# A change to a kernel

A Trainium2 kernel in raw Bass. Each change is traced through the code before it is run; then its result is given, and at the end why.

## The inputs

From the reference program:

~~~python
kernel_name = 'mk_seq_preln_d2_jaxref_r4_1acac3'
~~~

The reference program's inputs, by name, type and shape:

~~~text
L0_attn_x: float32 [4, 2048, 256]
L0_attn_ln1_w: float32 [256]
L0_attn_mu_r: float32 [256]
L0_attn_mu_k: float32 [256]
L0_attn_mu_v: float32 [256]
L0_attn_mu_w: float32 [256]
L0_attn_mu_g: float32 [256]
L0_attn_Wr: float32 [256, 256]
L0_attn_Wk: float32 [256, 256]
L0_attn_Wv: float32 [256, 256]
L0_attn_Wg: float32 [256, 256]
L0_attn_Wo: float32 [256, 256]
L0_attn_w0: float32 [256]
L0_attn_wA: float32 [256, 64]
L0_attn_wB: float32 [64, 256]
L0_attn_u: float32 [16, 16]
L0_attn_gn_w: float32 [16, 16]
L0_attn_gn_b: float32 [16, 16]
L0_attn_ln2_w: float32 [256]
L0_attn_ffn_w1: float32 [256, 1024]
L0_attn_ffn_w2: float32 [1024, 256]
L0_ffn_shared_up: float32 [2, 128, 256]
L0_ffn_shared_down: float32 [2, 256, 128]
L0_ffn_routed_up: float32 [16, 128, 256]
L0_ffn_routed_down: float32 [16, 256, 128]
L0_ffn_router_w: float32 [16, 256]
L1_attn_W_in: float32 [1024, 256]
L1_attn_W_conv: float32 [512, 1, 4]
L1_attn_b_conv: float32 [512]
L1_attn_W_x: float32 [32, 512]
L1_attn_W_dt: float32 [512, 512]
L1_attn_b_dt: float32 [512]
L1_attn_W_out: float32 [256, 512]
L1_attn_A_log: float32 [512, 16]
L1_attn_D: float32 [512]
L1_ffn_router_w0: float32 [256, 32]
L1_ffn_wg0: float32 [32, 256, 128]
L1_ffn_wu0: float32 [32, 256, 128]
L1_ffn_wd0: float32 [32, 128, 256]
L1_ffn_router_w1: float32 [256, 32]
L1_ffn_wg1: float32 [32, 256, 128]
L1_ffn_wu1: float32 [32, 256, 128]
L1_ffn_wd1: float32 [32, 128, 256]
~~~

## The kernel

This version passes the check below. Parts that the changes do not touch are left out, as marked.

~~~python
from contextlib import ExitStack
import concourse.bass as bass
from concourse import mybir
P = 128
ALU = mybir.AluOpType
ACT = mybir.ActivationFunctionType
F32 = mybir.dt.float32
EPS_LN = 1e-5
EPS_RMS = 1e-6
EPS_GN = 1e-5
LANE_STEP = 8192
A_COLS = ("mu_r", "mu_k", "mu_v", "mu_w", "mu_g", "ln1_w", "ln2_w", "w0", "u")
A_COLS_BY_VALUE = ("gn_w", "gn_b")
class Mark:
    def __init__(self, lane, ordinal, body):
        self.lane, self.ordinal, self.body = lane, ordinal, body
class Lane:
    def __init__(self, nc, engine, name, stack):
        self.engine = engine
        self.sem = stack.enter_context(nc.semaphore(name))
        self.pause = stack.enter_context(nc.semaphore(name + "_pause"))
        self.base, self.count, self.waited, self.body, self.last = 0, 0, {}, 0, None
    def begin(self, base, body):
        self.base, self.count, self.waited, self.body = base, 0, {}, body
    def mark(self, instruction):
        self.count += 1
        instruction.then_inc(self.sem, 1)
        self.last = Mark(self, self.count, self.body)
        return self.last
    def after(self, *marks):
        for m in marks:
            if m is None or m.body != self.body or self.waited.get(m.lane, 0) >= m.ordinal:
                continue
            self.waited[m.lane] = m.ordinal
            self.engine.wait_ge(m.lane.sem, m.lane.base + m.ordinal)
    def after_alone(self, *marks):
        self.after(*marks)
        self.engine.sem_inc(self.pause, 1)
    def finish(self):
        assert self.count < LANE_STEP
        if self.count:
            self.engine.wait_ge(self.sem, self.base + self.count)
        self.engine.sem_inc(self.sem, LANE_STEP - self.count)
class Lanes:
    def __init__(self, nc, phase, stack):
        self.pe = Lane(nc, nc.tensor, f"{phase}_pe", stack)
        self.act = Lane(nc, nc.scalar, f"{phase}_act", stack)
        self.dve = Lane(nc, nc.vector, f"{phase}_dve", stack)
        self.pool = Lane(nc, nc.gpsimd, f"{phase}_pool", stack)
        self.sp = Lane(nc, nc.sync, f"{phase}_sp", stack)
        self.all = [self.pe, self.act, self.dve, self.pool, self.sp]
        self.bodies = 0
    def begin(self, index):
        self.bodies += 1
        for lane in self.all:
            lane.begin(index * LANE_STEP + 1, self.bodies)
        for lane in self.all:
            for other in self.all:
                if other is not lane:
                    lane.engine.wait_ge(other.sem, other.base)
        self.sp.engine.sem_inc(self.sp.pause, 1)
    def prime(self):
        for lane in self.all:
            lane.engine.sem_inc(lane.sem, 1)
    def finish(self):
        for lane in self.all:
            lane.finish()
    def so_far(self):
        return [lane.last for lane in self.all if lane.last is not None]
class Banks:
    def __init__(self, tensor, first, count):
        self.tensor, self.first, self.count, self.turn = tensor, first, count, 0
        self.freed = [None] * count
    def begin(self):
        self.turn, self.freed = 0, [None] * self.count
    def take(self, lane):
        i = self.turn % self.count
        self.turn += 1
        assert self.freed[i] != "held"
        lane.after(self.freed[i])
        self.freed[i] = "held"
        return i, self.tensor[:, self.first + i, :]
    def claim(self, lane):
        while all(f == "held" for f in self.freed):
            yield
        while self.freed[self.turn % self.count] == "held":
            self.turn += 1
        return self.take(lane)
class Shared:
    def __init__(self, tensor):
        self.tensor, self.readers = tensor, []
    def claim(self, *lanes):
        for lane in lanes:
            lane.after(*self.readers)
        self.readers = []
class Background:
    def __init__(self, *streams):
        self.streams = [[rate, 0.0, list(stages)] for rate, stages in streams]
    def pull(self):
        for stream in self.streams:
            stream[1] += stream[0]
            while stream[1] >= 1 and stream[2]:
                stream[1] -= 1
                self.advance(stream[2])
            stream[1] = min(stream[1], 1.0)
    @staticmethod
    def advance(stages):
        try:
            next(stages[0])
        except StopIteration:
            stages.pop(0)
    def advance_all(self):
        for _, _, stages in self.streams:
            if stages:
                self.advance(stages)
    def drain(self, until=lambda: False):
        while any(stages for _, _, stages in self.streams) and not until():
            self.advance_all()
def abreast(*stages):
    stages = list(stages)
    while stages:
        for stage in list(stages):
            try:
                next(stage)
            except StopIteration:
                stages.remove(stage)
            yield
def load(nc, sem, pairs):
    for dst, src in pairs:
        nc.sync.dma_start(dst, src).then_inc(sem, 16)
    return 16 * len(pairs)
class Columns:
    sent = 0
def matmuls(nc, out, pairs):
    for n, (lhsT, rhs) in enumerate(pairs):
        Columns.sent += 2 * max(P, out.shape[1])
        last = nc.tensor.matmul(out, lhsT, rhs, start=(n == 0), stop=(n == len(pairs) - 1))
    return last
def layer0_phase(nc, psum, consts, I, L, sems, x_in, x_out, second_layer):
    C, D, H, DK, LORA, F = 512, 256, 16, 16, 64, 1024
    E, SH, TOP = 16, 2, 4
    KB, TL, HP, FB = D // P, C // P, P // DK, F // P
    NCH = x_in.shape[0] * x_in.shape[1] // C
    HALF = C // 2
    with ExitStack() as st, ExitStack() as scanning:
        sb = lambda name, shape, dt=F32: st.enter_context(nc.sbuf_tensor("a_" + name, shape, dt))
        brief = lambda name, shape, dt=F32: scanning.enter_context(nc.sbuf_tensor("a_" + name, shape, dt, side="right"))
        sem = lambda name: sems.enter_context(nc.semaphore("a_" + name))
        pe, act, dve, pool, sp = L.pe, L.act, L.dve, L.pool, L.sp
        s_load, s_mid, s_late, s_xa, s_vout, s_gout = sem("load"), sem("mid"), sem("late"), sem("xa"), sem("vout"), sem("gout")
        s_xb, s_store = ([sem(f"{n}{i}") for i in range(2)] for n in ("xb", "store"))
        W = {n: brief(n, [P, KB, D]) for n in ("Wr", "Wk", "Wv", "Wg")}
# ... lines 153 to 161 left out
        col_pack = sb("cols", [P, len(names), KB])
        cols = {n: col_pack[:, i, :] for i, n in enumerate(names)}
        ident, neghalf = consts["ident"], consts["neghalf"]
# ... lines 165 to 168 left out
        NV, NS, NP = 6, 4, 6
        kv, S, prod = brief("kv", [P, NV, C + 1]), brief("S", [P, NS, C + 1]), brief("prod", [P, NP, C])
        v_rows = nc.dram_tensor("v_rows", (2, D, C), F32).ap()
# ... lines 172 to 181 left out
        NHE, NHF, NG = 4, 2, 3
# ... lines 183 to 185 left out
        g_rows = nc.dram_tensor("g_rows", (2, E, C), F32).ap()
# ... lines 187 to 193 left out
        R = {n: sb("router_" + n, w) for n, w in (("peak", [P, TL]), ("total", [P, TL]), ("prob", [P, TL, E]), ("best", [P, TL, 8]), ("chosen", [P, TL, E]))}
# ... lines 195 to 210 left out
        for i in range(2):
            m_first = dve.mark(nc.vector.memset(decay[i][:, :, 0], 1.0))
        dve.engine.wait_ge(s_load, loaded_first)
        dve.after(m_first)
        dve.mark(nc.vector.tensor_scalar(col_pack[:, len(A_COLS):, :], col_pack[:, len(A_COLS):, :], 0.5, None, ALU.mult))
        for lane in (act, pool):
            lane.after(m_set)
        for lane in (act, pe):
            lane.engine.wait_ge(s_load, loaded_first)
        chunk_of = lambda view, c: view[:, c, :, :]
        chunks_out = x_out.rearrange("(c t p) d -> p c t d", p=P, t=TL)
        OB, EB, FD, G = 0, Banks(psum, 2, 2), Banks(psum, 4, 1), Banks(psum, 5, 3)
        flat = lambda ap: ap.rearrange("p a b -> p (a b)")
        m_done, in_small, now, ends = {}, [], [0], []
        def is_done(*names):
            return all(n in m_done for n in names)
        def rest(steps):
            until = now[0] + steps
            for _ in range(3 * steps):
                if now[0] >= until:
                    break
                yield
# ... lines 233 to 248 left out
        def log_root(v, square, eps, m):
            nc.scalar.preload_act_table_set("natural_log_exp_and_others")
            act.after(m)
            m = act.mark(nc.scalar.activation(v[:, :], square, ACT.Ln, bias=eps[:, 0:1]))
            act.after(m)
            return act.mark(nc.scalar.activation(v[:, :], v[:, :], ACT.Exp, scale=-0.5))
        def shifted(i, scale, m):
            dve.after(m)
            return dve.mark(nc.vector.scalar_tensor_tensor(out=shift[i][:, :], in0=mv[i][:, :, 0], scalar=-1.0, in1=scale, op0=ALU.mult, op1=ALU.mult))
        def scaled(dst, src, scale, bias):
            for t in range(TL):
                if t == TL // 2:
                    yield
                if bias is None:
                    m = act.mark(nc.scalar.activation(dst[:, t, :], src[:, t, :], ACT.Copy, scale=scale[:, t:t + 1]))
                else:
                    m = act.mark(nc.scalar.activation(dst[:, t, :], src[:, t, :], ACT.Identity, scale=scale[:, t:t + 1], bias=bias[:, t:t + 1]))
            return m
# ... lines 267 to 284 left out
        def load_xa(c):
            sp.after(m_done.get(("xa free", c - 1)), *(m_done["x1 free", c - 3] if c >= 3 else []))
            nc.sync.dma_start(xa[:, :, :], chunk_of(chunks_in, c)).then_inc(s_xa, 16)
        def load_xb(c):
            slot = c % 2
            if c >= 2:
                sp.engine.wait_ge(s_store[slot], 16 * (c // 2))
            nc.sync.dma_start(xb[slot][:, :, :], chunk_of(chunks_in, c)).then_inc(s_xb[slot], 16)
        def before(c):
            slot = c % 2
            rT, kT, vT = rk[slot][:, 0], rk[slot][:, 1], rv[slot]
# ... lines 296 to 319 left out
            def mixed(n, mu):
                buf = xm[n % 2]
                dve.after(xm_free[n % 2])
                for kb in range(KB):
                    dve.after(m_xx[kb])
                    m = dve.mark(nc.vector.scalar_tensor_tensor(out=buf[:, kb, :], in0=xx[:, kb, :], scalar=cols[mu][:, kb:kb + 1],
                                                                in1=hT[:, kb, 1:C + 1], op0=ALU.mult, op1=ALU.add))
                return buf, m
            def project(n, mu, w, dst, free):
                buf, m_x = mixed(n, mu)
                yield
                for ob in range(KB):
                    i, bank = yield from G.claim(pe)
                    pe.after(m_x)
                    m = xm_free[n % 2] = pe.mark(matmuls(nc, bank, [(w[:, kb, ob * P:(ob + 1) * P], buf[:, kb, :]) for kb in range(KB)]))
                    yield
                    act.after(m, *free)
                    m = G.freed[i] = act.mark(nc.scalar.copy(dst[:, ob, :], bank))
                return m
# ... lines 339 to 554 left out
        def feed_forward_out(c, half, j, sums, m_down):
            yield from rest(1)
            dve.after(m_down, m_done["summed x", c])
            part = flat(xb[c % 2][:, 2 * half:2 * half + 2, :])
            FD.freed[j] = m_done["mid", c, half] = dve.mark(nc.vector.tensor_tensor(part, part, sums, ALU.add))
# ... lines 560 to 632 left out
        def fetch_gate(c, e):
            if e == 0:
                sp.engine.wait_ge(s_gout, 16 * c + 16)
            n = c * E + e
            sp.after(m_done.get(("gate used", n - NG)))
            nc.sync.dma_start(g_rep[:, n % NG, :], g_rows[c % 2, e:e + 1, :].rearrange("a t -> (a t)").partition_broadcast(P)).then_inc(s_grep[n % NG], 16)
        def experts(c):
# ... lines 640 to 644 left out
            NE = SH + E
# ... lines 646 to 683 left out
        def experts_out(c, banks, m_down):
            slot = c % 2
            xb_ = xb[slot]
            yield from rest(2)
            dve.after(m_down, m_done["read x", c])
            for half, (i, bank) in enumerate(banks):
                part = flat(xb_[:, 2 * half:2 * half + 2, :])
                m = EB.freed[i] = dve.mark(nc.vector.tensor_tensor(part, part, bank, ALU.add))
            yield
            sp.after(m)
            nc.sync.dma_start(chunk_of(chunks_out, c), xb_[:, :, :]).then_inc(s_store[slot], 16)
            m_done["out", c] = True
        def block_work(expert_chunk, ff_chunk):
            work = experts(expert_chunk) if expert_chunk is not None else iter(())
            more, fed = True, ff_chunk is None
            while more or not fed:
                if not fed and is_done(("h2T", ff_chunk)):
                    yield from feed_forward(ff_chunk)
                    fed = True
                if more:
                    more = next(work, "end") != "end"
                yield
        steps = KB * DK
        CHAIN_RATE, BEFORE_RATE, NORM_RATE, LEAD = 3, 1.3, 1.5, 3
        PACE = 4800
# ... lines 709 to 715 left out
            def fetch_channel(g, s, c):
                hb, v = divmod(s, DK)
                sp.after(m_scan.get(g - NV))
                at = hb * P + 32 * (v % 4) + 8 * (v // 4)
                rows = v_rows[c % 2, at:at + HP, :]
                nc.sync.dma_start(kv[:, g % NV, 1:C + 1], rows.unsqueeze(1).broadcast_to([HP, DK, C])).then_inc(s_vrep[g % NV], 16)
# ... lines 722 to 798 left out
        def stages(c):
            def prepare():
                main, chain, inputs, ahead = [], [], [], [first] if c == 0 else []
                if c >= 1:
                    main.append(block_work(c - 2 if c >= 2 else None, c - 1))
                    chain.append(attention_out(c - 1))
                    inputs.append(expert_inputs(c - 1))
                if c + 1 < NCH:
                    ahead.append(before(c + 1))
                return main, chain, inputs, ahead, [head_norm(c, 0)]
            return prepare
        last = NCH - 1
        first = before(0)
# ... lines 812 to 816 left out
        left.streams[2][2].append(expert_inputs(last))
        while not is_done(("normed", last, 1)):
            left.advance_all()
        scanning.close()
        def wait_stored(engine, chunks=None):
            for slot in range(2):
                engine.wait_ge(s_store[slot], 16 * (NCH // 2 if chunks is None else len(range(slot, chunks, 2))))
        left.streams[3][2].append(second_layer(wait_stored, [m_done["o free bank", last, kb] for kb in range(KB)]))
        left.drain()
    return EB.freed[0]
def layer1_phase(nc, psum, consts, I, L, sems, Z, route_of, x_in, x_out):
    C, D, E, N, KC = 512, 256, 512, 16, 4
    KB, EB, TL, NCH = D // P, E // P, C // P, x_in.shape[0] // C
    PER_SEQ = 4
    NE, GR, TOP, EX = Z.ne, Z.GROUPS, Z.TOP, Z.EXPERTS
    AX = mybir.AxisListType.X
    with ExitStack() as st, ExitStack() as early:
        sb = lambda name, shape, dt=F32: st.enter_context(nc.sbuf_tensor("c_" + name, shape, dt))
        soon = lambda name, shape, dt=F32: early.enter_context(nc.sbuf_tensor("c_" + name, shape, dt, side="right"))
        sem = lambda name: sems.enter_context(nc.semaphore("c_" + name))
        pe, act, dve, pool, sp = L.pe, L.act, L.dve, L.pool, L.sp
        s_load, s_rest, s_xa, s_xb, s_store, s_bout = (sem(n) for n in ("load", "rest", "xa", "xb", "store", "bout"))
        ident, neghalf, eps = consts["ident"], consts["neghalf"], consts["eps"]
        norm = [None, None]
        small = lambda place, i: {n: place(f"{n}{i}", [P, TL, *w]) for n, w in (("stats", [6]), ("mv", [2]), ("rstd", []), ("shift", []))}
        wait_stored, bank_marks = yield
        dead = L.so_far()
        W_in, W_dt = soon("W_in", [P, KB, 2 * E]), soon("W_dt", [P, EB, E])
        W_B = soon("W_B", [P, EB, N])
        col_pack = soon("cols", [P, EB, N + KC + 3])
        A = col_pack[:, :, 0:N]
        conv_w = col_pack[:, :, N:N + KC]
        b_conv, b_dt, skip = (col_pack[:, :, N + KC + i:N + KC + i + 1] for i in range(3))
        taps, skip_diag = soon("taps", [P, EB, KC, P]), soon("skip_diag", [P, EB, P])
        xs, dt, dtx = ([soon(f"{n}0", [P, EB, C])] for n in ("xs", "dt", "dtx"))
        gate = [soon("gate0", [P, TL, E])]
        xa, xT = soon("xa", [P, TL, D]), soon("xT", [P, KB, C])
        pre, tmp = soon("pre", [P, EB, C + KC - 1]), soon("tmp", [P, 2, C])
        B = tmp[0:N, 1, :]
        norm[0] = small(soon, 0)
        NB = 4
        b_rows = nc.dram_tensor("b_rows", (2, N, C), F32).ap()
        s_brep = [sem(f"brep{i}") for i in range(N // NB)]
        s_sorted = [sem(f"sorted{i}") for i in range(2)]
        NR, NX, DA, ND = 8, 6, 3, 3
# ... lines 862 to 865 left out
        G, YB = Banks(psum, 0, 3), 6
        G.freed = [*bank_marks, "held"]
        per_chunk = 16 * TL * Z.picks
        m_done = {}
        def is_done(*names):
            return all(n in m_done for n in names)
        LAG, POOL_LAG, GAP, SIZES_FROM = 2, 5, 6, 38
        def pause(n):
            for _ in range(n):
                yield
# ... lines 876 to 900 left out
        def transposed(src, dst, blocks, m_src, m_free):
            marks, held = [], []
            for kb in range(blocks + LAG):
                if kb >= LAG:
                    i, bank, m = held[kb - LAG]
                    act.after(m, *m_free)
                    m = G.freed[i] = act.mark(nc.scalar.copy(dst[:, kb - LAG, :], bank))
                    marks.append(m)
                if kb < blocks:
                    i, bank = yield from G.claim(pe)
                    pe.after(m_src)
                    for t in range(TL):
                        m = nc.tensor.transpose(bank[:, t * P:(t + 1) * P], src[:, t, kb * P:(kb + 1) * P], ident[:, :])
                    held.append((i, bank, pe.mark(m)))
                yield
            return marks
        def load_xa(c):
            sp.after(m_done.get(("xa free", c - 1)))
            nc.sync.dma_start(xa[:, :, :], chunk_of(chunks_in, c)).then_inc(s_xa, 16)
        def load_xb(c):
            if c >= 1:
                sp.engine.wait_ge(s_store, c * 16)
                sp.after(m_done["xb free", c - 1])
            nc.sync.dma_start(xb[:, :, :], chunk_of(chunks_in, c)).then_inc(s_xb, 16)
        def opening():
            sp.after(*dead)
            loaded = load(nc, s_load, [(W_in[:, :, :], I["c_W_in"]), (col_pack[:, :, :], I["c_cols"]), (W_B[:, :, :], I["c_W_B"]), (W_dt[:, :, :], I["c_W_dt"])])
            wait_stored(sp.engine, 2)
            load_xa(0)
            yield from pause(12)
            act.engine.wait_ge(s_load, loaded)
            m = act.mark(nc.scalar.activation(A, A, ACT.Exp))
            yield
            dve.engine.wait_ge(s_load, loaded)
            dve.after(m)
            dve.mark(nc.vector.tensor_scalar(A, A, -1.0, None, ALU.mult))
            for e in range(EB):
                for j in range(KC):
                    dve.mark(nc.vector.tensor_scalar(taps[:, e, j, :], ident[:, :], conv_w[:, e, j:j + 1], None, ALU.mult))
                m = dve.mark(nc.vector.tensor_scalar(skip_diag[:, e, :], ident[:, :], skip[:, e, :], None, ALU.mult))
                yield
            pe.engine.wait_ge(s_load, loaded)
            pe.after(m)
            yield from prepare(0)
            yield from main(0)
            yield from abreast(sizes(0, 4), prepare(1))
        def prepare(c):
            dve.engine.wait_ge(s_xa, c * 16 + 16)
            m = yield from normalise(xa, xa, norm[0], (), ())
            yield
            marks = yield from transposed(xa, xT, KB, m, [m_done.get(("xT free", c - 1))])
            m_done["xa free", c] = marks[-1]
            if c + 1 < NCH:
                load_xa(c + 1)
            m_done["xT", c] = marks
        def main(c):
# ... lines 957 to 973 left out
            def inner(e0):
# ... lines 975 to 999 left out
                for e, i, bank, m in held:
                    act.after(m, *scanned)
                    m_xs[e] = G.freed[i] = act.mark(nc.scalar.activation(xs_[:, e, :], bank, ACT.Silu, bias=b_conv[:, e, :]))
            for e0 in range(0, EB, 2):
                yield from inner(e0)
                yield
# ... lines 1006 to 1008 left out
            def gates(t0):
                held = []
                for t in (t0, t0 + 1):
                    i, bank = yield from G.claim(pe)
                    pe.after(*marks)
                    m = pe.mark(matmuls(nc, bank, [(xT[:, kb, t * P:(t + 1) * P], W_in[:, kb, E:2 * E]) for kb in range(KB)]))
                    held.append((t, i, bank, m))
                    yield
                yield
                for t, i, bank, m in held:
                    act.after(m, *y_marks)
                    m_gate[t] = G.freed[i] = act.mark(nc.scalar.activation(gate_[:, t, :], bank, ACT.Silu))
                m_done["xT free", c] = m
            yield from gates(0)
            i, bank = yield from G.claim(pe)
            pe.after(*m_xs.values())
            m = pe.mark(matmuls(nc, bank[0:N, :], [(W_B[:, e, :], xs_[:, e, :]) for e in range(EB)]))
            yield from pause(LAG)
            while c >= 1 and not is_done(("dt", c - 1, EB - 1)):
                yield
            act.after(m, m_done.get(("tmp free", 1)))
            m = G.freed[i] = act.mark(nc.scalar.copy(B, bank[0:N, :]))
            sp.after(m)
            nc.sync.dma_start(b_rows[slot], B).then_inc(s_bout, 16)
            m_done["stored", c] = True
            yield from gates(2)
            m_done["gate", c] = m_gate[TL - 1]
            m_done["xs", c] = list(m_xs.values())
        def sizes(c, gap=GAP):
            slot = c % 2
            xs_, dt_, dtx_ = xs[slot], dt[slot], dtx[slot]
            scanned = m_done.get(("scanned", c - 2), [])
            def step_size(e):
                i, bank = yield from G.claim(pe)
                pe.after(*m_done["xs", c])
                for k in range(EB):
                    m = nc.tensor.matmul(bank, W_dt[:, k, e * P:(e + 1) * P], xs_[:, k, :], start=(k == 0), stop=(k == EB - 1))
                    if k < EB - 1:
                        yield
                m = pe.mark(m)
                yield from pause(LAG + 1)
                act.after(m, *scanned, m_done.get(("tmp free", e % 2)))
                if e == 1:
                    act.engine.wait_ge(s_bout, c * 16 + 16)
                act.mark(nc.scalar.activation(tmp[:, e % 2, :], bank, ACT.Abs, bias=b_dt[:, e, :]))
                m = m_z = act.mark(nc.scalar.activation(bank, bank, ACT.Identity, bias=b_dt[:, e, :]))
                yield
                act.after(m)
                m = act.mark(nc.scalar.activation(tmp[:, e % 2, :], tmp[:, e % 2, :], ACT.Exp, scale=-1.0))
                act.after(m)
                m = act.mark(nc.scalar.activation(tmp[:, e % 2, :], tmp[:, e % 2, :], ACT.Ln, bias=1.0))
                yield from pause(LAG)
                dve.after(m, m_z)
                dve.after(*scanned)
                m = m_done["tmp free", e % 2] = dve.mark(nc.vector.scalar_tensor_tensor(
                    out=bank, in0=bank, scalar=0.0, in1=tmp[:, e % 2, :], op0=ALU.max, op1=ALU.add))
                yield
                dve.after(m, *scanned)
                m = m_done["dtx", c, e] = dve.mark(nc.vector.tensor_tensor(dtx_[:, e, :], bank, xs_[:, e, :], ALU.mult))
                yield
                act.after(m, *scanned)
                G.freed[i] = m_done["dt", c, e] = act.mark(nc.scalar.copy(dt_[:, e, :], bank))
            yield
            nc.scalar.preload_act_table_set("natural_log_exp_and_others")
            yield from staggered([step_size(e) for e in range(EB)], gap)
        def staggered(stages, gap):
            running, k = [], 0
            while stages or running:
                if stages and k % gap == 0:
                    running.append(stages.pop(0))
                k += 1
                for stage in list(running):
                    if next(stage, "end") == "end":
                        running.remove(stage)
                yield
        def after_scan(c):
# ... lines 1085 to 1123 left out
            yield
            marks = yield from transposed(xn_, yT, KB, m_xn, [])
            m_done["xn free", c] = marks[-1]
            yield
            pe.after(*marks)
            weights = route.weights[:, c * TL:(c + 1) * TL, :].rearrange("p t (g k) -> p (t g) k", g=GR)
            m = yield from router(nc, L, G, yT, W_router, R, iota, weights, GR, EX, TOP, LAG)
            chosen = R["chosen"][:, :, :].rearrange("p (t g) e -> p t (g e)", t=TL)
            dve.after(m_xn)
            if c < 2:
                dve.mark(nc.vector.tensor_scalar(xn_[:, :, D], token_row[:, :], float(c * C * TOP), None, ALU.add))
            ahead = route.ahead
            dve.after(m, m_done.get("ahead"))
            m = dve.mark(nc.vector.tensor_copy(ahead[:, 0, :], ahead[:, TL, :]))
            for t in range(TL):
                dve.after(m)
                m = dve.mark(nc.vector.tensor_tensor(ahead[:, t + 1, :], ahead[:, t, :], chosen[:, t, :], ALU.add))
            m_done["ahead"] = m
            yield from pause(LAG)
            i, bank = yield from G.claim(pe)
            pe.after(m)
            ranks = bank[:, 0:TL * NE]
            if c == NCH - 1:
                j, counts = yield from G.claim(pe)
                m_all = pe.mark(matmuls(nc, counts[:, 0:NE], [(ones[:, :], ahead[:, TL, :])]))
            pairs = [(tri[:, :], R["chosen"][:, :, :].rearrange("p r e -> p (r e)")), (ones[:, :], ahead[:, 0:TL, :].rearrange("p t e -> p (t e)"))]
            if c < NCH - 1:
                pairs.append((ones[0:1, :], route.room[0:1, :].unsqueeze(1).broadcast_to([1, TL, NE])))
            m_rank = m_done["yT free", c] = pe.mark(matmuls(nc, ranks, pairs))
            yield from pause(LAG)
            dve.after(m_rank)
            if c == NCH - 1:
                dve.after(m_all)
                m = G.freed[j] = dve.mark(nc.vector.tensor_scalar(over[:, :], counts[:, 0:NE], float(Z.room), None, ALU.is_gt))
                dve.after(m)
                for g in range(GR):
                    mine = slice(g * EX, (g + 1) * EX)
                    m = dve.mark(nc.vector.tensor_tensor_scan(route.to_annex[:, mine], ones[:, 0:EX], over[:, mine], 0.0, ALU.mult, ALU.add))
                dve.after(m)
                m = dve.mark(nc.vector.tensor_scalar(route.to_annex[:, :], route.to_annex[:, :], float(Z.annex), float(Z.annexes - Z.room - Z.annex), ALU.mult, ALU.add))
# ... lines 1164 to 1167 left out
                moved = R["prob"][:, :, :].rearrange("p (t g) e -> p t (g e)", t=TL)
                in_bank = ranks.rearrange("p (t e) -> p t e", t=TL)
                dve.after(m)
                m = dve.mark(nc.vector.tensor_scalar(moved, in_bank, float(Z.room), None, ALU.is_ge))
# ... lines 1172 to 1188 left out
        def sort_rows(c):
# ... lines 1190 to 1197 left out
            for k in range(TOP):
                if k:
                    yield from pause(POOL_LAG)
                    pool.engine.wait_ge(s_sorted[c % 2], c // 2 * per_chunk + per_chunk // TOP)
                    pool.after_alone(pool.mark(nc.gpsimd.tensor_tensor(route.xn[c % 2][:, :, D], route.xn[c % 2][:, :, D], ones[:, 0:TL], ALU.add)))
                for t in range(TL):
                    for g in range(GR):
# ... lines 1205 to 1208 left out
                        yield
            m_done["sorted", c] = True
        steps = EB * N
        AFTER_RATE, MAIN_RATE, SORT_RATE, AHEAD = 1.2, 0.8, 0.4, 2
        def fetch_rows(c, k, m):
            if k == 0:
                sp.engine.wait_ge(s_bout, c * 16 + 16)
            sp.after(m)
            nc.sync.dma_start(Brep[:, k * NB:(k + 1) * NB, :], b_rows[c % 2, k * NB:(k + 1) * NB, :].partition_broadcast(P)).then_inc(s_brep[k], 16)
        def scans():
            m_da, m_dbx, m_scan, m_sum, m_kept = ({} for _ in range(5))
            total = NCH * steps
            background = Background((AFTER_RATE, []), (MAIN_RATE, []), (SORT_RATE, []), (1.0, []), (1.0, []))
            after, ahead, sort, due, next_in = (stream[2] for stream in background.streams)
            def begin_sizes(c):
                if not is_done(("sizes", c)):
                    m_done["sizes", c] = True
                    due.append(sizes(c))
                    if c + 1 < NCH:
                        next_in.append(prepare(c + 1))
            m_done["sizes", 0] = True
            for k in range(N // NB):
                fetch_rows(0, k, None)
# ... lines 1232 to 1304 left out
            after.append(after_scan(NCH - 1))
            sort.append(sort_rows(NCH - 1))
            background.drain()
            return marks
        last_bank = yield opening()
        G.freed[2] = last_bank
# ... lines 1311 to 1314 left out
        route = route_of()
        tri, ones = route.tri, route.ones
        W_out, W_router, iota = sb("W_out", [P, EB, D]), sb("W_router", [P, KB, NE]), sb("iota", [P, 32])
        token_row, two_chunks = sb("token_row", [P, TL]), sb("two_chunks", [P, TL])
        xb, yT = sb("xb", [P, TL, D]), sb("yT", [P, EB, C])
        norm[1] = small(sb, 1)
        at_pick = sb("at_pick", [P, TL * GR, TOP, EX])
        place, over = sb("place", [P, TL, GR, TOP]), sb("over", [P, NE])
        R = router_buffers(nc, st, "c", GR, EX, TOP)
        gate.append(sb("gate1", [P, TL, E]))
        for buffers, n in ((xs, "xs"), (dt, "dt"), (dtx, "dtx")):
            buffers.append(sb(n + "1", [P, EB, C]))
        Brep = sb("Brep", [P, N, C])
        dbx, hs = sb("dbx", [P, NX, C]), sb("hs", [P, NR, C])
        carry = sb("carry", [P, EB, N])
        rest_loaded = load(nc, s_rest, [(W_out[:, :, :], I["c_W_out"]), (W_router[:, :, :], I["d_router"]), (iota[:, :], I["iota"]),
                                        (tri[:, :], I["tri"]), (token_row[:, :], I["token_row"]), (route.room[:, :], I["d_room"])])
        dve.mark(nc.vector.memset(route.ahead[:, TL, :], 0.0))
        dve.mark(nc.vector.memset(ones[:, :], 1.0))
        dve.mark(nc.vector.memset(two_chunks[:, :], float(2 * C * TOP - (TOP - 1))))
        scanned_out = scans()
        route.ended = s_store, 16 * NCH
        route.sorted = s_sorted, NCH // 2 * per_chunk
        route.scanned = scanned_out
def router(nc, L, G, xT, W_router, R, iota, weights, groups, experts, top, lag=1):
    TL, KB = 4, 2
    NE = groups * experts
# ... lines 1342 to 1344 left out
    i, bank = yield from G.claim(pe)
# ... lines 1346 to 1380 left out
    dve.mark(nc.vector.scalar_tensor_tensor(out=weights, in0=best[:, :, 0:top], scalar=0.5, in1=per_total.unsqueeze(2).broadcast_to([P, rows, top]), op0=ALU.mult, op1=ALU.mult))
# ... lines 1382 to 1386 left out
    return dve.mark(nc.vector.tensor_reduce(R["chosen"][:, :, :], R["onehot"][:, :, :, :].rearrange("p r s e -> p r e s"), mybir.AxisListType.X, ALU.add))
def router_buffers(nc, st, name, groups, experts, top):
    rows = 4 * groups
    shapes = {"peak": [P, rows], "total": [P, rows], "prob": [P, rows, experts], "best": [P, rows, 8], "index_f": [P, rows, top],
              "onehot": [P, rows, top, experts], "chosen": [P, rows, experts]}
    R = {n: st.enter_context(nc.sbuf_tensor(f"{name}_{n}", s, F32)) for n, s in shapes.items()}
    R["mv"] = st.enter_context(nc.sbuf_tensor(f"{name}_router_mv", [P, 4, 2], F32))
    R["rstd"] = st.enter_context(nc.sbuf_tensor(f"{name}_router_rstd", [P, 4], F32))
    R["index"] = st.enter_context(nc.sbuf_tensor(f"{name}_index", [P, rows, 8], mybir.dt.uint32))
    return R
class SortedExperts:
    GROUPS, EXPERTS, TOP, SLOTS = 2, 32, 2, 128
    def __init__(self, tokens):
        self.picks = self.GROUPS * self.TOP
        self.ne = self.GROUPS * self.EXPERTS
        self.tiles = tokens * self.TOP // self.SLOTS + self.EXPERTS
        self.room = tokens - 2 * self.SLOTS
        self.pitch = self.room + self.SLOTS
        self.annex = 3 * self.SLOTS
        self.annexes = self.EXPERTS * self.pitch
        assert 3 * (self.room + 1) > tokens * self.TOP
        self.zeros = self.annexes + 2 * self.annex
        self.rows = self.zeros + self.SLOTS
        self.width = 256 + 1
        self.results = tokens * self.TOP
class Route:
    def __init__(self, nc, st, tokens, sorted_rows):
        Z = self.sizes = SortedExperts(tokens)
        self.sorted_rows = sorted_rows
        sb = lambda name, shape, dt=F32: st.enter_context(nc.sbuf_tensor("route_" + name, shape, dt))
        self.weights = sb("weights", [P, tokens // P, Z.picks])
        self.room, self.to_annex = sb("room", [P, Z.ne]), sb("to_annex", [P, Z.ne])
        self.xn = [sb(f"xn{i}", [P, 4, Z.width]) for i in range(2)]
        self.to_row = sb("to_row", [P, 2, 4, Z.picks], mybir.dt.int32)
        self.ahead = sb("ahead", [P, 5, Z.ne])
        self.tri, self.ones = sb("tri", [P, P]), sb("ones", [P, P])
def sorted_experts_phase(nc, psum, consts, I, L, sems, route, x_in, results, out):
    Z = route.sizes
    C, D = 512, 256
    KB, TL, TT = D // P, C // P, x_in.shape[0] // P
    PK, NE, E, TOP, GR, SL = Z.picks, Z.ne, Z.EXPERTS, Z.TOP, Z.GROUPS, Z.SLOTS
    NCH, NT = TT // TL, Z.tiles
    I32 = mybir.dt.int32
    WE = (KB + 1) * 2 * P
    weights, ones, before, ident = route.weights, route.ones, route.ahead[:, TL, :], consts["ident"]
    NX, NY, N3, NID, AHEAD = 8, 6, 4, 16, 6
    BLOCK = 4
    with ExitStack() as st:
        sb = lambda name, shape, dt=F32: st.enter_context(nc.sbuf_tensor("d_" + name, shape, dt))
        sem = lambda name: sems.enter_context(nc.semaphore("d_" + name))
        pe, act, dve, pool, sp = L.pe, L.act, L.dve, L.pool, L.sp
        s_load, s_out = sem("load"), sem("out")
        s_w = [sem(f"w{i}") for i in range(E // BLOCK)]
        s_x, s_y, s_acc = ([sem(f"{n}{i}") for i in range(k)] for n, k in (("x", NX), ("y", NY), ("acc", NCH)))
        s_pad = [sem(f"pad{i}") for i in range(NE // BLOCK)]
        LATE = 8
        PLACES = 2 * E - LATE
        w = st.enter_context(nc.sbuf_tensor("d_w", [P, PLACES * WE], F32, side="right"))
        UNIT = 2 * TOP * D
        units = TT // 2
        SECOND, LATER = (PLACES - E) * WE, (PLACES - LATE) * WE
        acc = w[:, LATER - TT * D:LATER].rearrange("p (t d) -> p t d", d=D)
        BEFORE = LATER - TT * D
# ... lines 1450 to 1452 left out
        NG1 = len(got)
        assert NG0 >= 2 and NG1 <= units
        s_got = [sem(f"got{i}") for i in range(NG1)]
        xs, ys = sb("xs", [P, NX, Z.width]), sb("ys", [P, NY, D])
        xT, h, hT = sb("xT", [P, N3, D]), sb("h", [P, N3, P]), sb("hT", [P, N3, P])
        counts, free, whole = sb("counts", [NE, 1]), sb("free", [NE, 1]), sb("whole", [NE, 1], I32)
# ... lines 1459 to 1463 left out
        def passing(rows, width):
            scratch[0] += width
            return w[0:rows, scratch[0] - width:scratch[0]]
        plan, of_f, pad_f = passing(NE, NE + NT + GR), passing(1, 2 * GR * NT), passing(1, NE)
        unused, aside, turn, late = (passing(1, GR * NT) for _ in range(4))
        PITCH, ROOM, ANNEX, ANNEXES, ZEROS = (n // SL for n in (Z.pitch, Z.room, Z.annex, Z.annexes, Z.zeros))
        one_row = passing(1, NT)
        to_end, tile_no, in_group = plan[:, 0:NE], plan[:, NE:NE + NT], plan[:, NE + NT:]
        def fetch_weights(g, n):
            at = (PLACES - 2 - (g * E + 2 * n) % PLACES) * WE
            block = w[:, at:at + 2 * WE].rearrange("p (e k) -> p e k", e=2)
            nc.sync.dma_start(block, I["d_experts"][2 * n + g * E:2 * n + g * E + 2].rearrange("e p k -> p e k")).then_inc(s_w[2 * n // BLOCK], 16)
        sp.after(*route.scanned)
        EARLY = 6
# ... lines 1478 to 1481 left out
        for lane in (sp, pe, act, dve):
            lane.after(*(m for m in marks if m.lane is not pool))
            lane.engine.wait_ge(*s_stored)
        nc.sync.dma_start(plan, I["d_plan"]).then_inc(s_load, 16)
        nc.sync.dma_start(aside_row[:, :], I["d_aside_row"]).then_inc(s_load, 16)
        for n in range(EARLY, E // 2):
            fetch_weights(0, n)
# ... lines 1489 to 1501 left out
        pe.after(m)
        pe.engine.wait_ge(s_load, 32)
        m_end = pe.mark(nc.tensor.matmul(psum[0:NE, 1, 0:1], to_end, counts[:, :], start=True, stop=True))
        dve.engine.wait_ge(s_load, 32)
        dve.after(m)
        dve.after(dve.mark(nc.vector.tensor_scalar(free[:, :], counts[:, :], -1.0, float(PITCH), ALU.mult, ALU.add)))
# ... lines 1508 to 1569 left out
        TB, GU, HT, DN = (Banks(psum, i, 2) for i in (0, 2, 4, 6))
        m_T, m_xT, m_up, m_h, m_hT, m_hx, m_dn, m_y, m_to = ({} for _ in range(9))
        at_row, at_w, at_pad = {}, {}, {}
        def numbers(table, at, engine, last):
            return nc.values_load_multi_w_load_instructions(table[0:1, at:at + 4], engines=[engine], min_val=0, max_val=last,
                                                            skip_runtime_bounds_check_because="the plan is clamped on the chip")[1]
        padded = lambda block: 16 * (BLOCK + (block % (E // BLOCK) == 0))
        def pad(block):
            g = block * BLOCK // E
            if block * BLOCK % E == 0:
                nc.sync.dma_start(tiles_of[g][ZEROS], zeros[:, :]).then_inc(s_pad[block], 16)
            for row in numbers(of_pad, block * BLOCK, nc.sync.engine, Z.rows - SL):
                nc.sync.dma_start(route.sorted_rows[g][bass.ds(row, SL), :], zeros[:, :]).then_inc(s_pad[block], 16)
        def fetch_rows(j):
            if j % BLOCK == 0 and j % NT < E:
                block = (j // NT * E + j % NT) // BLOCK
                sp.engine.wait_ge(s_pad[block], padded(block))
            if j % 4 == 0:
                for k, v in enumerate(numbers(of_tile, (j // NT * 2 + 1) * NT + j % NT, nc.sync.engine, Z.rows // SL - 1)):
                    at_row[j + k] = v
            sp.after(m_T.get(j - NX), m_to.get(j - NX))
            nc.sync.dma_start(xs[:, j % NX, :], row_of(j, at_row.pop(j))).then_inc(s_x[j % NX], 16)
        def scatter(j):
            pool.after_alone(m_y[j], m_to[j])
            nc.gpsimd.indirect_dma_start(out=results[j // NT], in_=ys[:, j % NY, :], in_offset=None,
                                         out_offset=bass.IndirectOffsetOnAxis(ap=to_row[:, j % NID:j % NID + 1], axis=0),
                                         bounds_check=Z.results + NID * P - 1).then_inc(s_y[j % NY], 16)
        def fetch_sums(c):
            sp.after(m_dn[NT - 1])
            nc.sync.dma_start(acc[:, c * TL:(c + 1) * TL, :], chunk_of(x_in, c)).then_inc(s_acc[c], 16)
        m_used = {}
        def fetch_results(g, u):
            if u == 0:
                sp.after(m_dn[(g + 1) * NT - 1])
                for slot in range(NY):
                    sp.engine.wait_ge(s_y[slot], 16 * len(range(slot, (g + 1) * NT, NY)))
            n = (NG0, NG1)[g]
            sp.after(m_used.get((g, u - n, TOP - 1)))
            nc.sync.dma_start(got[u % n], results_of[g][:, u, :, :, :]).then_inc(s_got[u % n], 16)
        def got_before(i):
            return len(range(i, units, NG0)) if i < NG0 else 0
        def add_results(g, u, k):
            i = u % (NG0, NG1)[g]
            if k == 0:
                dve.engine.wait_ge(s_got[i], 16 * (u // (NG0, NG1)[g] + 1 + (got_before(i) if g else 0)))
                if g == 0 and u % 2 == 0:
                    dve.engine.wait_ge(s_acc[u // 2], 16)
            dve.after(m_used.get((g, u, k - 1)))
            for t in range(2):
                m = dve.mark(nc.vector.scalar_tensor_tensor(out=acc[:, 2 * u + t, :], in0=got[i][:, t, k, :], scalar=weights[:, 2 * u + t, g * TOP + k:g * TOP + k + 1],
                                                            in1=acc[:, 2 * u + t, :], op0=ALU.mult, op1=ALU.add))
            m_used[g, u, k] = m
        sp.after(m_plan, m_pad, m_zeros)
        pe.after(m_plan)
        PADS = 3
        for block in range(PADS):
            pad(block)
        for slot in range(2):
# ... lines 1628 to 1731 left out
        for i in range(NCH):
            nc.sync.wait_ge(s_acc[i], 16)
        nc.sync.wait_ge(s_out, 16 * NCH)
        nc.all_engine_barrier()
def build(nc, I, out):
    with ExitStack() as st:
        T, D = out.shape[0] * out.shape[1], out.shape[2]
        consts = {"ident": st.enter_context(nc.sbuf_tensor("ident", [P, P], F32)),
                  "eps": st.enter_context(nc.sbuf_tensor("eps", [P, 1], F32)),
                  "neghalf": st.enter_context(nc.sbuf_tensor("neghalf", [P, 8], F32))}
        psum = st.enter_context(nc.psum_tensor("psum", [P, 8, 512], F32))
        x2, x3 = (nc.dram_tensor(n, (T, D), F32).ap() for n in ("x2", "x3"))
        sorted_rows = [nc.dram_tensor(f"sorted_rows{g}", (SortedExperts(T).rows, SortedExperts(T).width), F32).ap() for g in range(SortedExperts.GROUPS)]
        results = [nc.dram_tensor(f"results{g}", (SortedExperts(T).results + 16 * P, D), F32).ap() for g in range(SortedExperts.GROUPS)]
        L, sems = Lanes(nc, "all", st), st
        routes = []
        def route_of():
            routes.append(Route(nc, st, T, sorted_rows))
            return routes[0]
# ... lines 1751 to 1756 left out
def next_or_end(stages, value):
    try:
        stages.send(value)
    except StopIteration:
        return True
    return False
def shape_constants():
# ... lines 1764 to 1766 left out
    mask = np.tile((np.arange(chunks + 1) % per_seq != 0)[None, :], (P, 1))
    tokens, per_group = 4 * 2048, 32
    Z = SortedExperts(tokens)
    e, tiles = np.arange(Z.ne), np.arange(Z.tiles)
    same_group = e[:, None] // per_group == e[None, :] // per_group
    room = np.tile(np.arange(per_group) * Z.pitch, Z.GROUPS)[None, :]
    plan = [same_group & (e[:, None] <= e[None, :]), np.tile(tiles, (Z.ne, 1)), e[:, None] // per_group == np.arange(Z.GROUPS)[None, :]]
# ... lines 1774 to 1777 left out
    return {"same_head": (p[:, None] % 8 == p[None, :] % 8).astype(np.float32) / dk, "to_value": to_value,
            "of_head": (h[:, None] == p[None, :] % 8).astype(np.float32),
            "tri": (p[:, None] < p[None, :]).astype(np.float32), "d_plan": np.concatenate([a.astype(np.float32) for a in plan], axis=1),
            "d_room": np.tile(room, (P, 1)).astype(np.float32), "d_aside_row": (p[:, None] + P * np.arange(16)[None, :]).astype(np.float32),
            "token_row": (Z.TOP * (p[:, None] + P * np.arange(4)[None, :])).astype(np.float32),
            "iota": np.tile(np.arange(32, dtype=np.float32), (P, 1)), "ident": np.eye(P, dtype=np.float32),
            "chunk_mask": mask.astype(np.float32)}
def value_order():
    import numpy as np
    p = np.arange(P)
    rows = (p % 8) * 16 + (p % 32) // 8 * 4 + p // 32
    return np.concatenate([rows, rows + P])
def by_rows(w):
    return w.reshape(-1, P, w.shape[-1]).transpose(1, 0, 2)
# ... lines 1792 to 1822 left out
def kernel(**inputs):
# ... lines 1824 to 1830 left out
    for name, a in list(layouts(inputs).items()) + list(shape_constants().items()):
        a = _np.ascontiguousarray(a)
        arrays[f"in_{name}"] = a
        aps[name] = nc.dram_tensor(f"in_{name}", a.shape, _mybir.dt.from_np(a.dtype), kind="ExternalInput").ap()
    out = nc.dram_tensor("out_x", inputs["L0_attn_x"].shape, _mybir.dt.float32, kind="ExternalOutput").ap()
# ... lines 1836 to 1839 left out
~~~

## The check

Each version is built for the chip and then run in the instruction-level simulator with its race detector on. The run must end, and the outputs must be finite and agree with the reference within bounds. A version can fail by a data race, a semaphore race, a deadlock, NaN or inf, wrong values, a read of memory that it has not written, or a refusal by the build. The simulator fills memory that was never written with NaN and refuses most reads of bytes that still belong to an earlier tile. The race detector takes semaphore waits and drains, with what follows from them, as order. Queue order serves between TensorE's matmuls and transposes, except in the row-tile case below; on another engine it does not order a compute instruction's write after an earlier compute instruction's read, whatever the distance. It also counts as data races, when nothing orders them, two engines on one PSUM bank and 32-partition quadrant, reads included; two matmuls from different row tiles of one tiling mode into one bank and quadrant; and two Pool instructions in which different Q7 cores both read or both write the same 16 partitions, the cores being counted from each operand's start partition. A wait on an engine's compute instruction covers its earlier compute instructions. Most reads of SBUF or PSUM bytes last written under another tensor's name are refused, padding included.

## Change 1, to the kernel above

~~~diff
--- before.py
+++ after.py
@@ -842,7 +842,7 @@
         wait_stored, bank_marks = yield
         dead = L.so_far()
         W_in, W_dt = soon("W_in", [P, KB, 2 * E]), soon("W_dt", [P, EB, E])
-        W_B = soon("W_B", [P, EB, N])
+        W_B = soon("W_B", [P, EB, 2 * N])
         col_pack = soon("cols", [P, EB, N + KC + 3])
         A = col_pack[:, :, 0:N]
         conv_w = col_pack[:, :, N:N + KC]
@@ -852,7 +852,8 @@
         gate = [soon("gate0", [P, TL, E])]
         xa, xT = soon("xa", [P, TL, D]), soon("xT", [P, KB, C])
         pre, tmp = soon("pre", [P, EB, C + KC - 1]), soon("tmp", [P, 2, C])
-        B = tmp[0:N, 1, :]
+        B = tmp[:, 1, 0:P]
+        B_DMAS = TL
         norm[0] = small(soon, 0)
         NB = 4
         b_rows = nc.dram_tensor("b_rows", (2, N, C), F32).ap()
@@ -924,7 +925,7 @@
             nc.sync.dma_start(xb[:, :, :], chunk_of(chunks_in, c)).then_inc(s_xb, 16)
         def opening():
             sp.after(*dead)
-            loaded = load(nc, s_load, [(W_in[:, :, :], I["c_W_in"]), (col_pack[:, :, :], I["c_cols"]), (W_B[:, :, :], I["c_W_B"]), (W_dt[:, :, :], I["c_W_dt"])])
+            loaded = load(nc, s_load, [(W_in[:, :, :], I["c_W_in"]), (col_pack[:, :, :], I["c_cols"]), (W_B[:, :, 0:N], I["c_W_B"]), (W_B[:, :, N:], I["c_W_B"]), (W_dt[:, :, :], I["c_W_dt"])])
             wait_stored(sp.engine, 2)
             load_xa(0)
             yield from pause(12)
@@ -1022,14 +1023,19 @@
             yield from gates(0)
             i, bank = yield from G.claim(pe)
             pe.after(*m_xs.values())
-            m = pe.mark(matmuls(nc, bank[0:N, :], [(W_B[:, e, :], xs_[:, e, :]) for e in range(EB)]))
+            for e in range(EB):
+                for t in range(TL):
+                    m = nc.tensor.matmul(bank[2 * N * t:2 * N * (t + 1), 0:P], W_B[:, e, :], xs_[:, e, t * P:(t + 1) * P],
+                                         start=(e == 0), stop=(e == EB - 1), skip_group_check=True)
+            m = pe.mark(m)
             yield from pause(LAG)
             while c >= 1 and not is_done(("dt", c - 1, EB - 1)):
                 yield
             act.after(m, m_done.get(("tmp free", 1)))
-            m = G.freed[i] = act.mark(nc.scalar.copy(B, bank[0:N, :]))
+            m = G.freed[i] = act.mark(nc.scalar.copy(B, bank[:, 0:P]))
             sp.after(m)
-            nc.sync.dma_start(b_rows[slot], B).then_inc(s_bout, 16)
+            for t in range(TL):
+                nc.sync.dma_start(b_rows[slot][:, t * P:(t + 1) * P], B[2 * N * t:2 * N * t + N, :]).then_inc(s_bout, 16)
             m_done["stored", c] = True
             yield from gates(2)
             m_done["gate", c] = m_gate[TL - 1]
@@ -1049,7 +1055,7 @@
                 yield from pause(LAG + 1)
                 act.after(m, *scanned, m_done.get(("tmp free", e % 2)))
                 if e == 1:
-                    act.engine.wait_ge(s_bout, c * 16 + 16)
+                    act.engine.wait_ge(s_bout, (c + 1) * B_DMAS * 16)
                 act.mark(nc.scalar.activation(tmp[:, e % 2, :], bank, ACT.Abs, bias=b_dt[:, e, :]))
                 m = m_z = act.mark(nc.scalar.activation(bank, bank, ACT.Identity, bias=b_dt[:, e, :]))
                 yield
@@ -1132,12 +1138,11 @@
             dve.after(m_xn)
             if c < 2:
                 dve.mark(nc.vector.tensor_scalar(xn_[:, :, D], token_row[:, :], float(c * C * TOP), None, ALU.add))
-            ahead = route.ahead
+            ahead, ahead_next = route.ahead[c % 2], route.ahead[(c + 1) % 2][:, 0, :]
             dve.after(m, m_done.get("ahead"))
-            m = dve.mark(nc.vector.tensor_copy(ahead[:, 0, :], ahead[:, TL, :]))
             for t in range(TL):
+                m = dve.mark(nc.vector.tensor_tensor(ahead[:, t + 1, :] if t + 1 < TL else ahead_next, ahead[:, t, :], chosen[:, t, :], ALU.add))
                 dve.after(m)
-                m = dve.mark(nc.vector.tensor_tensor(ahead[:, t + 1, :], ahead[:, t, :], chosen[:, t, :], ALU.add))
             m_done["ahead"] = m
             yield from pause(LAG)
             i, bank = yield from G.claim(pe)
@@ -1145,7 +1150,7 @@
             ranks = bank[:, 0:TL * NE]
             if c == NCH - 1:
                 j, counts = yield from G.claim(pe)
-                m_all = pe.mark(matmuls(nc, counts[:, 0:NE], [(ones[:, :], ahead[:, TL, :])]))
+                m_all = pe.mark(matmuls(nc, counts[:, 0:NE], [(ones[:, :], ahead_next)]))
             pairs = [(tri[:, :], R["chosen"][:, :, :].rearrange("p r e -> p (r e)")), (ones[:, :], ahead[:, 0:TL, :].rearrange("p t e -> p (t e)"))]
             if c < NCH - 1:
                 pairs.append((ones[0:1, :], route.room[0:1, :].unsqueeze(1).broadcast_to([1, TL, NE])))
@@ -1212,7 +1217,7 @@
         AFTER_RATE, MAIN_RATE, SORT_RATE, AHEAD = 1.2, 0.8, 0.4, 2
         def fetch_rows(c, k, m):
             if k == 0:
-                sp.engine.wait_ge(s_bout, c * 16 + 16)
+                sp.engine.wait_ge(s_bout, (c + 1) * B_DMAS * 16)
             sp.after(m)
             nc.sync.dma_start(Brep[:, k * NB:(k + 1) * NB, :], b_rows[c % 2, k * NB:(k + 1) * NB, :].partition_broadcast(P)).then_inc(s_brep[k], 16)
         def scans():
@@ -1329,7 +1334,7 @@
         carry = sb("carry", [P, EB, N])
         rest_loaded = load(nc, s_rest, [(W_out[:, :, :], I["c_W_out"]), (W_router[:, :, :], I["d_router"]), (iota[:, :], I["iota"]),
                                         (tri[:, :], I["tri"]), (token_row[:, :], I["token_row"]), (route.room[:, :], I["d_room"])])
-        dve.mark(nc.vector.memset(route.ahead[:, TL, :], 0.0))
+        dve.mark(nc.vector.memset(route.ahead[0][:, 0, :], 0.0))
         dve.mark(nc.vector.memset(ones[:, :], 1.0))
         dve.mark(nc.vector.memset(two_chunks[:, :], float(2 * C * TOP - (TOP - 1))))
         scanned_out = scans()
@@ -1418,7 +1423,7 @@
         self.room, self.to_annex = sb("room", [P, Z.ne]), sb("to_annex", [P, Z.ne])
         self.xn = [sb(f"xn{i}", [P, 4, Z.width]) for i in range(2)]
         self.to_row = sb("to_row", [P, 2, 4, Z.picks], mybir.dt.int32)
-        self.ahead = sb("ahead", [P, 5, Z.ne])
+        self.ahead = [sb(f"ahead{i}", [P, 4, Z.ne]) for i in range(2)]
         self.tri, self.ones = sb("tri", [P, P]), sb("ones", [P, P])
 def sorted_experts_phase(nc, psum, consts, I, L, sems, route, x_in, results, out):
     Z = route.sizes
@@ -1428,7 +1433,7 @@
     NCH, NT = TT // TL, Z.tiles
     I32 = mybir.dt.int32
     WE = (KB + 1) * 2 * P
-    weights, ones, before, ident = route.weights, route.ones, route.ahead[:, TL, :], consts["ident"]
+    weights, ones, before, ident = route.weights, route.ones, route.ahead[NCH % 2][:, 0, :], consts["ident"]
     NX, NY, N3, NID, AHEAD = 8, 6, 4, 16, 6
     BLOCK = 4
     with ExitStack() as st:
~~~

### Trace

1. The diff in order.
- `W_B` becomes [P, EB, 2N].
- `B` becomes `tmp[:, 1, 0:P]`, and `B_DMAS = TL` is new.
- `opening` loads `W_B` twice.
- `main` makes 16 matmuls into four 32-partition quadrants of one bank, one [128, 128] copy, and four stores into `b_rows`.
- `sizes` and `fetch_rows` wait for `(c + 1) * B_DMAS * 16` on `s_bout`.
- `after_scan` uses two `ahead` buffers and drops the `tensor_copy`; the last count matmul reads `ahead_next`.
- The memset moves to `route.ahead[0][:, 0, :]`, `Route.ahead` becomes two [P, 4, NE] tensors, and `before` reads `route.ahead[NCH % 2][:, 0, :]`.

2. `W_B` load. With N = 16, columns 0:16 and 16:32 each get a [P, 4, 16] DMA, so every byte is written before use. `load` returns 16 * 5 = 80, and the PE runs `wait_ge(s_load, loaded)` with that value. The destinations are disjoint. Nothing is left unwritten.

3. Matmuls. `lhsT` is [128, 32] and `rhs` is [128, 128]. The output is `bank[32t:32t+32, 0:128]`, starting at partition 0, 32, 64 or 96, which the Trainium skill (TensorE) lists as the legal column tile positions. Does a start at e = 0, t = 1 spoil the sum begun at t = 0? The PSUM page of the Trainium skill measures the zero region as the bank times the written quadrants, and each t owns one quadrant. For t = 2 the order is start at e = 0, add at e = 1 and 2, stop at e = 3. All use K = 128, so there are no different row tiles. `skip_group_check=True` turns off the check on interleaved groups.

4. Copy and stores. `pe.mark(m)` covers the last matmul and the earlier ones; the copy reads 128 x 128 values, all written. It waits for `("tmp free", 1)`, and the loop before it holds until `("dt", c-1, 3)` is done, so the last reader of slot 1 is e = 3 of chunk c-1. Rows 32t to 32t+15 of `B` hold the 16 state rows for tokens 128t to 128t+127; rows 32t+16 to 32t+31 are duplicates. The store's source and destination are both [16, 128], and four stores fill [16, 512]. The values match the old layout.

5. `s_bout`. Chunk 0 raises it to 64, chunk 1 to 128, chunk 15 to 1024; the waits ask for 64, 128 and 1024. Can chunk c+1's increments satisfy chunk c's wait? The copy for c+1 follows `("dt", c, EB - 1)` in the code, so ACT has already passed the wait at e == 1 of `sizes(c)`, and `sp.after(m)` then holds the next stores. Four DMAs share the semaphore, but only their full sum is awaited. `Abs` on `tmp[:, 1, :]` follows that wait, closing the overwrite of `B`. The left-out lines of `scans` cannot be checked for another wait.

6. `ahead` chain.
- c = 0: t = 0, 1, 2 write a0[1], a0[2], a0[3], and t = 3 writes a1[0].
- c = 1 reads a1[0], fills a1[1..3] and writes a0[0].
- c = 15 reads a1[0] and leaves the total in a0[0].

`dve.after(m)` follows each step, so every read of a just-written row has its wait. The memset of a0[0] precedes `dve.after(m, ...)` on the same lane and is covered.

Chunk c+1 writes a(c%2)[0], which the PE read in the rank matmul of c. Chunk c's `dve.after(m_rank)` stands before, and the `after` stream runs one generator at a time, so the write is ordered.

`m_all` reads `ahead_next` after `pe.after(m)`, with m the t = 3 add. For the last phase NCH = 64 // 4 = 16, so `before` is a0[0], the same place. Left-out lines of `after_scan` cannot be checked for other uses of `ahead`.

7. Space at the start of `scans`. Growth is 4 * 16 * 4 = 256 bytes for `W_B` and 8 * 256 - 5 * 256 = 768 for `ahead`, 1024 in all. Does the phase have that much? Bytes per partition after the change:
- Early weights and columns: W_in 8192, W_dt 8192, W_B 512, cols 368, taps 8192, skip_diag 2048: 27504.
- Early work: xs0, dt0, dtx0 24576, gate0 8192, xa 4096, xT 4096, pre 8240, tmp 4096, norm 160: 53456. Early total 80960.
- Late: W_out 4096, W_router 512, iota 128, token_row and two_chunks 32, xb 4096, yT 8192, norm 160, at_pick 2048, place 64, over 256: 19584.
- Router: 32 + 32 + 1024 + 256 + 64 + 2048 + 1024 + 32 + 16 + 256 = 4784.
- gate1 8192, xs1, dt1, dtx1 24576, Brep 32768, dbx 12288, hs 16384, carry 256: 94464. Late total 118832.
- Route: weights 1024, room and to_annex 512, xn 8224, to_row 128, ahead 2048, tri and ones 1024: 12960.
- Constants: 512 + 4 + 32 = 548.

The sum is 80960 + 118832 + 12960 + 548 = 213300.

8. Are these live together? The early weights, `taps`, `xs[0]` and `tmp` serve `main(c)` and `sizes(c)` for later chunks, which run inside `scans`, while the late buffers and the route also exist there. The single `early` stack cannot release some and keep others. The SBUF page of the Trainium skill gives 224 KiB active less 16 KiB of DMA scratch, about 208 KiB, or 212992 bytes. The sum exceeds that by 308 bytes without alignment padding or any unseen allocation.

Before the change the sum was 213300 - 1024 = 212276, which fits with 716 to spare, less than one further 2048-byte row of `hs` or `dbx`. The passing kernel is therefore consistent with this limit. The printed declarations `G, YB = Banks(psum, 0, 3), 6` leave banks 3 to 5 free, which is room for `ND = 3` buffers outside SBUF; their actual place is in a left-out line. Whether `kernel` changes the scratch size is also left out.

9. Sorted phase. `w` is 56 * 768 * 4 = 172032; xs, ys, xT, h and hT add 22560; route and constants add 13508; the total is 208100 plus counts, free, whole and the left-out tables. That total cannot be formed fully, and the layer-1 sum is the tighter one in any case.

10. Weighing. The arithmetic, semaphore counts and orders of the changed code close. The remaining fault is the allocation: 1024 bytes added where about 716 were free, met while the kernel is built, before anything runs and on every schedule. The uncertain point is a scratch size set in unseen lines. A refusal for lack of SBUF space is expected.

Verdict before the run: the build refuses it (chance of passing: 27 in 100).

### Result

The version was refused by the build.

~~~text
AssertionError: ran out of SBUF while allocating tensor c_hs (dt.float32[128, 8, 512]); need 16384B, have 15968B (base=132352, top=148320)
  line 1759, in <lambda>: for _ in iter(lambda: next_or_end(second, last_bank), True):
  line 1764, in next_or_end: stages.send(value)
  line 1333, in layer1_phase: dbx, hs = sb("dbx", [P, NX, C]), sb("hs", [P, NR, C])
  line 834, in <lambda>: sb = lambda name, shape, dt=F32: st.enter_context(nc.sbuf_tensor("c_" + name, shape, dt))
~~~

## Trying a fix

Steps 7, 8 and 10 found this fault. The message puts it at `c_hs`: 16384 bytes wanted, 15968 left, 416 short, and `carry` adds 256. A repair must free 672. Five `ahead` rows return 768: alternating total rows 0 and TL share rows 1 to 3.

~~~diff
--- before.py
+++ after.py
@@ -1139,8 +1139,9 @@
             if c < 2:
                 dve.mark(nc.vector.tensor_scalar(xn_[:, :, D], token_row[:, :], float(c * C * TOP), None, ALU.add))
-            ahead, ahead_next = route.ahead[c % 2], route.ahead[(c + 1) % 2][:, 0, :]
+            ahead, row_at = route.ahead, [TL * (c % 2), *range(1, TL), TL * ((c + 1) % 2)]
+            ahead_next = ahead[:, row_at[TL], :]
             dve.after(m, m_done.get("ahead"))
             for t in range(TL):
-                m = dve.mark(nc.vector.tensor_tensor(ahead[:, t + 1, :] if t + 1 < TL else ahead_next, ahead[:, t, :], chosen[:, t, :], ALU.add))
+                m = dve.mark(nc.vector.tensor_tensor(ahead[:, row_at[t + 1], :], ahead[:, row_at[t], :], chosen[:, t, :], ALU.add))
                 dve.after(m)
             m_done["ahead"] = m
@@ -1152,8 +1153,11 @@
                 j, counts = yield from G.claim(pe)
                 m_all = pe.mark(matmuls(nc, counts[:, 0:NE], [(ones[:, :], ahead_next)]))
-            pairs = [(tri[:, :], R["chosen"][:, :, :].rearrange("p r e -> p (r e)")), (ones[:, :], ahead[:, 0:TL, :].rearrange("p t e -> p (t e)"))]
-            if c < NCH - 1:
-                pairs.append((ones[0:1, :], route.room[0:1, :].unsqueeze(1).broadcast_to([1, TL, NE])))
-            m_rank = m_done["yT free", c] = pe.mark(matmuls(nc, ranks, pairs))
+            for t0, t1 in ((0, 1), (1, TL)):
+                pairs = [(tri[:, :], R["chosen"][:, t0 * GR:t1 * GR, :].rearrange("p r e -> p (r e)")),
+                         (ones[:, :], ahead[:, row_at[t0]:row_at[t0] + t1 - t0, :].rearrange("p t e -> p (t e)"))]
+                if c < NCH - 1:
+                    pairs.append((ones[0:1, :], route.room[0:1, :].unsqueeze(1).broadcast_to([1, t1 - t0, NE])))
+                m = matmuls(nc, ranks[:, t0 * NE:t1 * NE], pairs)
+            m_rank = m_done["yT free", c] = pe.mark(m)
             yield from pause(LAG)
             dve.after(m_rank)
@@ -1335,5 +1339,5 @@
         rest_loaded = load(nc, s_rest, [(W_out[:, :, :], I["c_W_out"]), (W_router[:, :, :], I["d_router"]), (iota[:, :], I["iota"]),
                                         (tri[:, :], I["tri"]), (token_row[:, :], I["token_row"]), (route.room[:, :], I["d_room"])])
-        dve.mark(nc.vector.memset(route.ahead[0][:, 0, :], 0.0))
+        dve.mark(nc.vector.memset(route.ahead[:, 0, :], 0.0))
         dve.mark(nc.vector.memset(ones[:, :], 1.0))
         dve.mark(nc.vector.memset(two_chunks[:, :], float(2 * C * TOP - (TOP - 1))))
@@ -1424,5 +1428,5 @@
         self.xn = [sb(f"xn{i}", [P, 4, Z.width]) for i in range(2)]
         self.to_row = sb("to_row", [P, 2, 4, Z.picks], mybir.dt.int32)
-        self.ahead = [sb(f"ahead{i}", [P, 4, Z.ne]) for i in range(2)]
+        self.ahead = sb("ahead", [P, 5, Z.ne])
         self.tri, self.ones = sb("tri", [P, P]), sb("ones", [P, P])
 def sorted_experts_phase(nc, psum, consts, I, L, sems, route, x_in, results, out):
@@ -1434,5 +1438,5 @@
     I32 = mybir.dt.int32
     WE = (KB + 1) * 2 * P
-    weights, ones, before, ident = route.weights, route.ones, route.ahead[NCH % 2][:, 0, :], consts["ident"]
+    weights, ones, before, ident = route.weights, route.ones, route.ahead[:, TL * (NCH % 2), :], consts["ident"]
     NX, NY, N3, NID, AHEAD = 8, 6, 4, 16, 6
     BLOCK = 4
~~~

The 768 bytes returned exceed the 672 missing, leaving 96 after `carry`. Each rank column block is a complete accumulation group, so the second start clears only bits, not the first block's data. DVE passes `m_rank` before the next chunk rewrites a row. The remaining risks are a left-out allocation, a left-out reader of `ahead`, and the untested `bank[2 * N * t:...]` matmuls and store waits that the refusal hid. Chance of passing: 76 in 100.

The patched version passed the check.

The run confirms that the five-row `ahead` fits and that the code hidden by the refusal passes; the patched version was not run on a chip. The patch cures the shortage for the check. It gives up the two separate buffers and still does without the `tensor_copy`, at the price of six rank matmuls per chunk instead of three, and four instead of two in the last. Narrowing `W_B` alone would return 256 bytes, too few.

## Why change 1 failed

All tensors live at one moment must fit together in a partition, those allocated from the right side included. The early weights are still held when the late buffers and the route fill the left side. The rule comes from the message; the sizes come from the code. Before the change, with the narrower `W_B` and the single five-row `ahead`, about 352 bytes were free after `carry`. The change adds 1024.

On a chip. The build refuses this version, so no program exists and nothing reaches a chip.

The trace in hindsight. Steps 7 and 8 decided it, adding the phase in bytes and finding the sum 308 bytes over the limit, with 1024 of them added by the change.

Step 10 is false in "1024 bytes added where about 716 were free": the message and `carry` leave 352 free. Step 8's "716 to spare" falls the same way; 364 bytes of padding or unseen allocation lie between its 308 and the real 672.

The doubt about the scratch size is settled: the message's top and base fit a 224 KiB limit with 16 KiB reserved. The patched version's pass also bears out the matmuls, stores and waits that the refusal had hidden.

To carry over. When a change widens or splits buffers in a phase that is nearly full, add up in bytes everything live together, including tensors on the other side of the memory, and allow for a few hundred bytes beyond the printed shapes.
